# A change to a kernel

A Trainium2 kernel in raw Bass. Each change is traced through the code before it is run; then its result is given, and at the end why.

## The inputs

From the reference program:

~~~python
kernel_name = 'mk_adaln_d2_jaxref_r4_989a66'
~~~

The reference program's inputs, by name, type and shape:

~~~text
L0_attn_x: float32 [8, 1024, 256]
L0_attn_W_qkv: float32 [256, 768]
L0_attn_W_out: float32 [256, 256]
L0_ffn_w_gate: float32 [704, 256]
L0_ffn_w_up: float32 [704, 256]
L0_ffn_w_down: float32 [256, 704]
L0_c: float32 [8, 256]
L0_wmod: float32 [256, 1536]
L1_attn_W_in: float32 [1024, 256]
L1_attn_conv_w: float32 [512, 1, 4]
L1_attn_conv_b: float32 [512]
L1_attn_W_x: float32 [96, 512]
L1_attn_W_dt: float32 [512, 64]
L1_attn_b_dt: float32 [512]
L1_attn_log_A: float32 [512, 16]
L1_attn_D_param: float32 [512]
L1_attn_W_out: float32 [256, 512]
L1_attn_ln_w: float32 [256]
L1_attn_ln_b: float32 [256]
L1_ffn_base_W: float32 [256, 256]
L1_ffn_base_b: float32 [256]
L1_ffn_shared_A: float32 [16, 256]
L1_ffn_shared_B: float32 [256, 16]
L1_ffn_routed_A: float32 [6, 16, 256]
L1_ffn_routed_B: float32 [6, 256, 16]
L1_ffn_router_W: float32 [6, 256]
L1_ffn_router_b: float32 [6]
L1_c: float32 [8, 256]
L1_wmod: float32 [256, 1536]
~~~

## The kernel

This version passes the check below. Parts that the changes do not touch are left out, as marked.

~~~python
import math
from contextlib import ExitStack
import numpy as np
import concourse.bass as bass
from concourse import mybir
F32 = mybir.dt.float32
BF16 = mybir.dt.bfloat16
I32 = mybir.dt.int32
ALU = mybir.AluOpType
ACT = mybir.ActivationFunctionType
AX = mybir.AxisListType
P = 128
T, D = 1024, 256
KD = D // P
QT = T // P
NH, HD = 16, 16
CH = 512
# ... lines 18 to 21 left out
NPART = 3
NPROD = 6
NROW = NPROD * HD
EDGE = 64
NEDGE = T // EDGE
KROWS = NROW + 2 * NPART + NEDGE
MASKED = -1.0e30
# ... lines 29 to 60 left out
def pipeline(eng, step, total, unroll, first, lag):
    for s in range(total + lag):
        step(At(s // unroll, unroll, s % unroll), s < total, s)
def setup(nc, A, S, K):
    sems = []
    with ExitStack() as local:
        def sb(name, shape, dt=F32):
            return local.enter_context(nc.sbuf_tensor(name, shape, dt))
        def sem(name):
            sems.append(nc.alloc_semaphore(name=name))
            return sems[-1]
        B = A["L0_c"].shape[0]
        psT = [local.enter_context(nc.psum_tensor(f"psT{i}", [P, 512], F32)) for i in range(4)]
        psM = local.enter_context(nc.psum_tensor("psM", [B, 3, 512], F32))
        ct = sb("ct", [P, 2, KD, B])
        sct = sb("sct", [P, 2, KD, B])
        wmod = sb("wmod", [P, 2, KD, 6 * D])
        mod = sb("mod_sb", [B, 2, 6, D])
        sgn = sb("sgn", [B, 2, 2, D])
        c_in, w_in, silu_done, mm_done, mod_raw, mod_sgn, mod_abs, mod_done, mod_st = (
            sem(n) for n in ("c_in", "wmod_in", "silu_c", "mod_mm", "mod_raw", "mod_sgn", "mod_abs", "mod_done", "mod_st"))
        id_set, id_done, tr_done, ev_done = sem("id_set"), sem("id_done"), sem("col_tr"), sem("col_ev")
        alp = K["alp"]
        al, alr, edge = sb("al", [P, P]), sb("alr", [P, 2, P]), sb("edge", [P, 2, T], BF16)
        al_in, al_step, edge_set, ones = sem("al_in"), sem("al_step"), sem("edge_set"), sem("ones")
        block = local.enter_context(nc.Block())
        @block.sync
        def _(sp):
            with nc.allow_non_contiguous_dma(reason="a few thousand elements, once"):
                for l in range(2):
                    for k in range(KD):
                        sp.dma_start(ct[:, l, k, :], A[f"L{l}_c"][:, k * P:(k + 1) * P].rearrange("b p -> p b")).then_inc(c_in, 16)
            sp.dma_start(al[:, :], A["alibi"]).then_inc(al_in, 16)
            for l in range(2):
                sp.dma_start(wmod[:, l, :, :], A[f"L{l}_wmod"].rearrange("(k p) n -> p k n", p=P)).then_inc(w_in, 16)
            sp.wait_ge(mod_done, 4)
            sp.dma_start(S["mod"], mod[:, :, :, :]).then_inc(mod_st, 16)
            sp.wait_ge(ones, 2)
            sp.wait_ge(al_step, 5)
            sp.wait_ge(mod_st, 16)
        @block.gpsimd
        def _(pool):
            pool.memset(K["ident"][:, :], 0.0).then_inc(id_set, 1)
            pool.memset(K["ident_bf"][:, :], 0.0).then_inc(id_set, 1)
            pool.memset(K["mask_qk"][:, :], 0.0).then_inc(id_set, 1)
            pool.wait_ge(id_set, 3)
# ... lines 107 to 113 stand in the diff
            pool.affine_select(out=q_edge, in_=q_edge, compare_op=ALU.is_ge, fill=0.0,
                               base=own - EDGE, pattern=[[1, T]], channel_multiplier=-EDGE).then_inc(edge_set, 1)
            pool.affine_select(out=k_edge, in_=k_edge, compare_op=ALU.is_ge, fill=0.0,
                               base=own, pattern=[[1, T]], channel_multiplier=-EDGE).then_inc(edge_set, 1)
            pool.wait_ge(edge_set, 4)
            pool.affine_select(out=k_edge, in_=k_edge, compare_op=ALU.is_ge, fill=0.0,
                               base=EDGE - 1 - own, pattern=[[-1, T]], channel_multiplier=EDGE).then_inc(edge_set, 1)
            pool.wait_ge(id_done, 3)
        @block.scalar
        def _(act):
            act.wait_ge(c_in, 16 * 2 * KD)
            act.activation(sct[:, :, :, :], ct[:, :, :, :], ACT.Silu).then_inc(silu_done, 1)
            act.wait_ge(edge_set, 6)
            for i, rows in enumerate((K["QS"], K["KS"])):
                rows = rows[NROW:KROWS, :, :, :].rearrange("p g h t -> p (g h) t")
                act.activation(rows, edge[NROW:KROWS, i, :].unsqueeze(1).to_broadcast(rows.shape), ACT.Copy).then_inc(ones, 1)
        @block.tensor
        def _(pe):
            pe.wait_ge(silu_done, 1)
            pe.wait_ge(w_in, 32)
            pe.wait_ge(id_done, 1)
            for l in range(2):
                wait(pe, mod_raw, l)
                for n in range(3):
                    for k in range(KD):
                        last = pe.matmul(psM[:, n, :], sct[:, l, k, :], wmod[:, l, k, n * 512:(n + 1) * 512],
                                         start=(k == 0), stop=(k == KD - 1))
                last.then_inc(mm_done, 1)
            pe.wait_ge(mod_done, 4)
            j = 0
            for (l, v) in ((0, SA), (0, CA), (1, SB), (1, CB)):
                for k in range(KD):
                    if j >= 4:
                        pe.wait_ge(ev_done, j - 3)
                    pe.transpose(psT[j % 4][:, 0:B], mod[:, l, v, k * P:(k + 1) * P], K["ident"][0:B, 0:B]).then_inc(tr_done, 1)
                    j += 1
        @block.vector
        def _(dve):
            dve.memset(edge[:, 0, :], MASKED).then_inc(edge_set, 1)
            dve.memset(edge[:, 1, :], 1.0).then_inc(edge_set, 1)
            dve.wait_ge(edge_set, 5)
            dve.memset(edge[NROW:NROW + 2 * NPART, :, :], 1.0).then_inc(edge_set, 1)
# ... lines 156 to 165 left out
            for l in range(2):
# ... lines 167 to 171 left out
                dve.tensor_scalar(sgn[:, l, :, :], gates, 0.0, 2.0, ALU.is_ge, ALU.mult).then_inc(mod_sgn, 1)
# ... lines 173 to 177 left out
                dve.scalar_tensor_tensor(out=gates, in0=sgn[:, l, :, :], scalar=-1.0, in1=gates, op0=ALU.add, op1=ALU.mult).then_inc(mod_done, 1)
                dve.tensor_scalar(scales, scales, 1.0, None, ALU.add).then_inc(mod_done, 1)
# ... lines 180 to 186 left out
def load_unit(sp, S, K, g, b):
    for j in range(NPROD):
        for dst, parts, off in ((K["QS"], Q_PARTS, 0), (K["KS"], K_PARTS, D)):
# ... lines 190 to 192 left out
def project_qkv(nc, A, S, K):
    sems = []
    with ExitStack() as local:
        def sb(name, shape, dt=F32):
            return local.enter_context(nc.sbuf_tensor(name, shape, dt))
        def ps(name, shape, dt=F32):
# ... lines 199 to 215 left out
        part = sb("a_part", [P, 2, NPART, 4, CH], BF16)
# ... lines 217 to 234 left out
        def _(sp):
# ... lines 236 to 240 left out
            def step(f, g, c):
# ... lines 242 to 245 left out
                if f is not None and isinstance(f.base, int) and f.base == 0 and f.k == 1:
                    for g_ in range(NG):
                        for p in range(NPART):
                            sp.dma_start(K["KS"][NROW + p:NROW + p + 1, g_, :, :], K["alp"][g_ * HG * QT:(g_ + 1) * HG * QT, p, :]).then_inc(S["alp_put"], 16)
# ... lines 250 to 253 left out
                if c is not None:
# ... lines 255 to 257 left out
                    for p in range(NPART):
# ... lines 259 to 267 left out
        def _(dve):
# ... lines 269 to 273 left out
            def step(f, g, c):
                if g is not None:
# ... lines 276 to 279 left out
                    for k in range(KD):
                        last = dve.tensor_scalar(hT[:, sl, k, :], tp[:, k, :], K["ca0"][:, k, bass.ds(b, 1)],
                                                 K["sa0"][:, k, bass.ds(b, 1)], ALU.mult, ALU.add)
# ... lines 283 to 310 left out
        def _(pool):
            pool.wait_ge(half_set, 3)
            def step(f, g, c):
# ... lines 314 to 318 left out
                pool.tensor_tensor(rstd[:, sl, :], mv[:, sl, :, 1], eps[:, :], ALU.add).then_inc(rs_step, 1)
# ... lines 320 to 326 left out
        def _(act):
            act.wait_ge(ones_set, 4)
            def coarse(c, m):
                wait(act, qk_done, c.times(4, m + 1))
                act.activation(part[:, c.k % 2, 0, m, :], qk[:, m, :], ACT.Copy, scale=HD ** -0.5 if m < 2 else 1.0).then_inc(hi_done, 1)
# ... lines 332 to 334 left out
            def step(f, g, c):
# ... lines 336 to 343 left out
                if f is not None:
# ... lines 345 to 347 left out
                    for t in range(CT):
                        last = act.activation(xn[:, sl, t, :], x[:, sl, t, :], ACT.Identity,
                                              bias=nmr[:, sl, t:t + 1], scale=rstd[:, sl, t:t + 1])
# ... lines 351 to 359 left out
        def _(pe):
            pe.wait_ge(w_in, 16)
            def step(f, g, c):
                if g is not None:
# ... lines 364 to 366 left out
                    for t in range(CT):
                        for k in range(KD):
                            last = pe.transpose(tp[:, k, t * P:(t + 1) * P], xn[:, sl, t, k * P:(k + 1) * P], K["ident"][:, :])
                    last.then_inc(tr_done, 1)
                if c is not None:
                    sl = c.k % 2
                    wait(pe, hT_done, c.times(1, 1))
                    for m in range(4):
                        wait(pe, rest_done, c.times(4, m - 3))
                        for k in range(KD):
                            last = pe.matmul(qk[:, m, :], wqkv[:, k, m * P:(m + 1) * P], hT[:, sl, k, :],
                                             start=(k == 0), stop=(k == KD - 1))
                        last.then_inc(qk_done, 1)
                    wait(pe, v_done, c.times(1, 0))
                    for t in range(CT):
                        for k in range(KD):
                            last = pe.matmul(vp[:, t, :], hT[:, sl, k, t * P:(t + 1) * P], wqkv[:, k, 2 * D:3 * D],
                                             start=(k == 0), stop=(k == KD - 1))
                    last.then_inc(v_mm, 1)
            chunks(pe, step)
    release(nc, sems)
def bank_pieces(last):
    pieces = []
    for i in range(QT):
        W = (QT - i) * P
        parts = [(0, CH), (1, W - CH)] if W > CH else [(0, W)]
        for c, w in parts:
            n = HG // 2 if last and i == QT - 1 else CH // w
            pieces += [(i, c, range(h, h + n), w) for h in range(0, HG, n)]
    return pieces
def attend(nc, A, S, K):
    sems = []
    with ExitStack() as local:
        def sb(name, shape, dt=F32):
            return local.enter_context(nc.sbuf_tensor(name, shape, dt))
        def ps(name, shape, dt=F32):
            return local.enter_context(nc.psum_tensor(name, shape, dt))
        def sem(name):
            sems.append(nc.alloc_semaphore(name="b_" + name))
            return sems[-1]
        B = A["L0_attn_x"].shape[0]
        NQ = HG * QT
        total = B * NG
        R0 = NROW
        NDMA = 2 * NPROD + 1
        RING = 3
        QS, KS, V = K["QS"], K["KS"], K["V"]
        Pr = sb("b_P", [P, 2, HG, T])
        Ps = sb("b_Ps", [P, 2, HG, 2 * P])
        SMALL = QT - 2
        G = sb("b_G", [P, 2, NQ])
        Gc = sb("b_Gc", [P, 2, 2, NQ])
        MAXES, EXPS = bank_pieces(True), bank_pieces(False)
        NM, NE_ = len(MAXES), len(EXPS)
        assert NM % RING == 0 and NE_ + 1 == NM
        G_AT = 4
        gT = sb("b_gT", [NQ, 2, P])
        gp = sb("b_gp", [NQ, 2, NPART, P], BF16)
        gr = sb("b_gr", [NQ, 2, P])
        OT = sb("b_OT", [P, T])
        O = sb("b_O", [P, QT, D])
        rden = sb("b_rden", [P, QT, HG])
        pS = ps("b_pS", [P, RING, CH])
        pT = ps("b_pT", [P, RING, CH])
        pO = ps("b_pO", [P, T])
        s_in = S["unit_in"]
        alp_put = S["alp_put"]
        sems += s_in + [alp_put]
        s_mm, s_max, g_tr, g_ev, g_step, g_joined, gc_set, g_parts = (
            sem(n) for n in ("s_mm", "s_max", "g_tr", "g_ev", "g_step", "g_joined", "gc_set", "g_parts"))
        g_put = [sem(f"g_put{g}") for g in range(NG)]
        t_mm, p_done, p_masked, pv_done, passed = sem("t_mm"), sem("p_done"), sem("p_masked"), sem("pv_done"), sem("passed")
        oT_out, o_tr, r_done, o_done, o_st = sem("oT_out"), sem("o_tr"), sem("r_done"), sem("o_done"), [sem("o_st0"), sem("o_st1")]
        block = local.enter_context(nc.Block())
        def units(eng, step):
            def at(n):
                return At(n // NG, NG, n % NG) if n < total else None
            step(at(0), None)
            step(at(1), None)
            for u in range(total):
                step(at(u + 2), at(u))
        def is_first(u):
            return isinstance(u.base, int) and u.base == 0 and u.k == 0
        def joined_before(m, u):
            if m is not None:
                return None if is_first(m) else m.back(1)
            n = u.base * NG + u.k + 1
            return At(n // NG, NG, n % NG) if n < total else None
        def turned_before(u):
            return None if u is None or is_first(u) else u.back(1)
        LAST = At(B - 1, NG, NG - 1)
        def is_diagonal(piece):
            i, c, heads, w = piece
            return c * CH + w == (QT - i) * P
        DIAGONALS = [j for j in range(NE_) if is_diagonal(EXPS[j])]
        ND = len(DIAGONALS)
# ... lines 463 to 466 left out
        def _(sp):
            for half in range(2):
                sp.sem_inc(o_st[half], 16)
            def load(m):
                wait(sp, pv_done, m.times(QT, -QT * (NG - 1)))
                load_unit(sp, S, K, m.k % NG, m.over(NG))
            def put_maxima(m):
                g, sl = m.k % NG, m.k % 2
                wait(sp, g_parts, m.times(1, 1))
                for p in range(NPART):
                    sp.dma_start(QS[R0 + NPART + p:R0 + NPART + p + 1, g, :, :], gp[:, sl, p, :]).then_inc(g_put[g], 16)
# ... lines 478 to 497 left out
        def _(pool):
            def split(m):
                g, sl = m.k % NG, m.k % 2
                if not (isinstance(m.base, int) and m.base * NG + m.k < 2):
                    wait(pool, g_put[(m.k - 2) % NG], m.back(2).over(NG, 16 * NPART, 16 * NPART))
                wait_before(pool, g_ev, m.times(1, 1), passed)
                pool.tensor_copy(gp[:, sl, 0, :], gT[:, sl, :]).then_inc(g_step, 1)
                wait(pool, g_step, m.times(3, 1))
                pool.tensor_tensor(gr[:, sl, :], gT[:, sl, :], gp[:, sl, 0, :], ALU.subtract).then_inc(g_step, 1)
                wait_before(pool, g_step, m.times(3, 2), passed)
                pool.tensor_copy(gp[:, sl, 1, :], gr[:, sl, :]).then_inc(g_step, 1)
                wait(pool, g_step, m.times(3, 3))
                pool.tensor_tensor(gp[:, sl, 2, :], gr[:, sl, :], gp[:, sl, 1, :], ALU.subtract).then_inc(g_parts, 1)
            def drop_masked(u, j):
                i, c, heads, w = EXPS[j]
                t = Ps[:, i - SMALL, :, :] if i >= SMALL else Pr[:, i % 2, :, :]
                own = t[:, heads[0]:heads[-1] + 1, c * CH + w - P:c * CH + w]
                wait_before(pool, p_done, u.times(NE_, j + 1), passed)
                pool.affine_select(out=own, in_=own, compare_op=ALU.is_ge, fill=0.0,
                                   base=0, pattern=[[0, len(heads)], [-1, P]], channel_multiplier=1).then_inc(p_masked, 1)
            def step(m, u):
                joined = joined_before(m, u)
                for j in range(NE_):
                    if j == G_AT and joined is not None:
                        split(joined)
                    if u is not None and j in DIAGONALS:
                        drop_masked(u, j)
            units(pool, step)
        @block.tensor
        def _(pe):
            pe.wait_ge(alp_put, 16 * NPART * NG)
            def scores(u, j):
                g, (i, c, heads, w) = u.k % NG, EXPS[j]
                kt = QT - 1 - i
                place = j if j < G_AT else j + 1
                wait(pe, p_done, u.times(NE_, sum((r if r < G_AT else r + 1) <= place - RING for r in range(NE_)) if place >= RING else j - RING + 1))
                if place == G_AT % RING:
                    wait(pe, g_ev, u.times(1, 1))
                if place == G_AT + RING:
                    after = 2 if not isinstance(u.base, int) or u.base * NG + u.k + 1 < total else 1
                    wait(pe, g_ev, u.times(1, after))
                for n, h in enumerate(heads):
                    p = pT[:, place % RING, n * w:(n + 1) * w]
                    last = pe.matmul(p, KS[0:KROWS, g, h, kt * P:(kt + 1) * P], QS[0:KROWS, g, h, c * CH:c * CH + w], start=True, stop=True)
                last.then_inc(t_mm, 1)
            def scores_for_max(m, j):
                g, (qt, c, heads, w) = m.k % NG, MAXES[j]
                wait(pe, s_max, m.times(NM, j - RING + 1))
# ... lines 546 to 554 stand in the diff
                if c == 0:
                    wait(pe, p_masked, u.times(ND, sum(EXPS[j][0] <= i for j in DIAGONALS)))
                    if i == 0:
                        wait(pe, o_done, u.times(1, 0))
                w = min(CH, (kt + 1) * P - c * CH)
                for h in range(HG):
                    last = pe.matmul(pO[h * VW:(h + 1) * VW, c * CH:c * CH + w], V[:, g, kt, h * VW:(h + 1) * VW],
                                     weights(i, h, c, w), start=(i == 0), stop=(i == QT - 1), skip_group_check=True)
                if (c + 1) * CH >= (kt + 1) * P:
                    last.then_inc(pv_done, 1)
            def turn_maxima(m, u):
                wait(pe, g_joined, m.times(1, 1))
                if u is not None:
                    wait(pe, p_done, u.times(NE_, G_AT - RING + 1))
                pe.transpose(pT[0:NQ, G_AT % RING, 0:P], G[:, m.k % 2, :], K["ident"][:, :]).then_inc(g_tr, 1)
            def turn(u):
                wait(pe, oT_out, u.times(1, 1))
                for t in range(QT):
                    last = pe.transpose(pO[:, t * P:(t + 1) * P], OT[:, t * P:(t + 1) * P], K["ident"][:, :])
                last.then_inc(o_tr, 1)
            VALUES = {12: (0, 0), 14: (0, 1), 18: (1, 0), 20: (1, 1), 24: (2, 0), 25: (2, 1), 29: (3, 0), 30: (3, 1), 33: (4, 0)}
            LATE_VALUES = {0: 5, 1: 6, 2: 7}
            def step(m, u):
                turned, joined = turned_before(u), joined_before(m, u)
                if m is not None:
                    wait(pe, s_in[m.k % NG], m.over(NG, 16 * NDMA, 16 * NDMA))
                if u is not None:
                    wait(pe, g_put[u.k % NG], u.over(NG, 16 * NPART, 16 * NPART))
                for j in range(NM):
                    if j == G_AT and joined is not None:
                        turn_maxima(joined, u)
                    if u is not None and j < NE_:
                        scores(u, j)
                    if m is not None:
                        scores_for_max(m, j)
                    if turned is not None and j in LATE_VALUES:
                        values(turned, LATE_VALUES[j], 0)
                    if turned is not None and j == 6:
                        turn(turned)
                    if u is not None and j in VALUES:
                        values(u, *VALUES[j])
            units(pe, step)
# ... lines 597 to 599 left out
        @block.scalar
        def _(act):
            def lift(u):
                wait(act, pv_done, u.times(QT, QT))
                wait(act, o_tr, u.times(1, 0))
                act.activation(OT[:, :], pO[:, :], ACT.Copy).then_inc(oT_out, 1)
            def lift_maxima(m):
                wait(act, g_tr, m.times(1, 1))
                wait(act, g_parts, m.times(1, -1))
                act.activation(gT[:, m.k % 2, :], pT[0:NQ, G_AT % RING, 0:P], ACT.Copy).then_inc(g_ev, 1)
            def step(m, u):
                turned, joined = turned_before(u), joined_before(m, u)
                for j in range(NE_):
                    if j == G_AT:
                        if turned is not None:
                            lift(turned)
                        if joined is not None:
                            lift_maxima(joined)
                    if u is not None:
                        i, c, heads, w = EXPS[j]
                        place = j if j < G_AT else j + 1
                        wait(act, t_mm, u.times(NE_, j + 1))
                        t = Ps[:, i - SMALL, :, :] if i >= SMALL else Pr[:, i % 2, :, :]
                        act.activation(t[:, heads[0]:heads[-1] + 1, c * CH:c * CH + w],
                                       pT[:, place % RING, 0:len(heads) * w].rearrange("p (h w) -> p h w", w=w), ACT.Exp).then_inc(p_done, 1)
            units(act, step)
            lift(LAST)
        @block.vector
        def _(dve):
            dve.memset(Gc[:, :, :, :], -MASKED).then_inc(gc_set, 1)
            dve.wait_ge(gc_set, 1)
            def normalise(u):
                g = u.k % NG
                o = pO[:, :].rearrange("p (t h c) -> p t h c", h=HG, c=VW)
                wait(dve, o_tr, u.times(1, 1))
                dve.reciprocal(rden[:, :, :], o[:, :, :, HD]).then_inc(r_done, 1)
                wait(dve, r_done, u.times(1, 1))
                if g % 2 == 0:
                    wait(dve, o_st[g // 2], u.over(NG, 16, 16))
                dve.tensor_tensor(O[:, :, g * HG * HD:(g + 1) * HG * HD].rearrange("p t (h c) -> p t h c", h=HG), o[:, :, :, 0:HD],
                                  rden[:, :, :].unsqueeze(3).to_broadcast([P, QT, HG, HD]), ALU.mult).then_inc(o_done, 1)
            def step(m, u):
                turned = turned_before(u)
# ... lines 643 to 651 stand in the diff
                    wait(dve, s_max, m.times(NM, NM))
                    wait(dve, g_tr, m.times(1, -1))
                    dve.tensor_tensor(G[:, m.k % 2, :], Gc[:, m.k % 2, 0, :], Gc[:, m.k % 2, 1, :], ALU.min).then_inc(g_joined, 1)
            units(dve, step)
            normalise(LAST)
    release(nc, sems)
FB = 16
FF = 704
KF = -(-FF // P)
FR = FF - (KF - 1) * P
ROUND = 1.5 * 2.0 ** 22
DOWN = 1.0 - 2.0 ** -23
EXPONENT = 0x7F800000
def blocks(t):
    return t.rearrange("p (b e) -> p b e", e=FB)
def spread(s, n):
    return s.unsqueeze(2).to_broadcast([s.shape[0], n // FB, FB])
def prepare(nc, A, S, K):
    sems = []
    with ExitStack() as local:
        def sb(name, shape, dt=F32):
            return local.enter_context(nc.sbuf_tensor("w_" + name, shape, dt))
        def sem(name):
            sems.append(nc.alloc_semaphore(name="w_" + name))
            return sems[-1]
        gate, up, down = sb("gate", [P, KF, D]), sb("up", [P, KF, D]), sb("down", [P, KD, FF])
        w_in, w_x, w_dt = sb("win", [P, 8, D]), sb("wx", [96, 512]), sb("wdt", [P, 4, 64])
        w_out, base, acat = sb("wout", [P, KD, 512]), sb("base", [P, KD, D]), sb("acat", [118, D])
        bcat = sb("bcat", [P, KD, 7, 16])
        W = max(KF * D, KD * FF)
        amax, scale, inv = sb("amax", [P, W // FB]), sb("scale", [P, W // FB]), sb("inv", [P, W // FB])
        v, e = sb("v", [P, W]), sb("e", [P, W])
        psT = [local.enter_context(nc.psum_tensor(f"w_psT{i}", [P, 512], F32)) for i in range(8)]
        ffn_in, turn_in, pads, q_step, q_done, tr, ev, bias_in = (sem(n) for n in ("ffn_in", "turn_in", "pads", "q_step", "q_done", "tr", "ev", "bias_in"))
        turns = []
        for r in range(8):
            for k in range(KD):
                if r < MD:
                    dst = K["w_inT"][:, k, r * P:(r + 1) * P]
                else:
                    dst = K["w_inT"][:, k, DN:2 * DN].rearrange("p (i m q) -> p m i q", m=MD, q=QB)[:, r - MD, :, :]
                turns.append((w_in[:, r, k * P:(k + 1) * P], dst))
        for k in range(4):
# ... lines 695 to 707 left out
        for n, w in enumerate((gate, up)):
# ... lines 709 to 741 left out
        def _(pe):
            pe.wait_ge(turn_in, 16 * (14 + KD * NQB))
            for j, (src, dst) in enumerate(turns):
# ... lines 745 to 749 left out
                pe.transpose(psT[j % 8][0:cols, 0:rows], src, K["ident"][0:rows, 0:rows]).then_inc(tr, 1)
        @block.scalar
        def _(act):
            for j, (src, dst) in enumerate(turns):
# ... lines 754 to 765 left out
        def _(dve):
# ... lines 767 to 774 left out
            for w, n in ((gate, KF * D), (up, KF * D), (down, KD * FF)):
                w = w[:, :, :].rearrange("p r k -> p (r k)")
                m = n // FB
                chained(dve.tensor_reduce(amax[:, 0:m], blocks(w), AX.X, ALU.max, apply_absolute_value=True))
                chained(dve.tensor_scalar(scale[:, 0:m], amax[:, 0:m], 1.0 / 6.0, 1e-12, ALU.mult, ALU.max))
                chained(dve.reciprocal(inv[:, 0:m], scale[:, 0:m]))
# ... lines 781 to 784 left out
                chained(dve.tensor_tensor(v[:, 0:n], v[:, 0:n], e[:, 0:n], ALU.add))
                chained(dve.tensor_tensor(v[:, 0:n], v[:, 0:n], e[:, 0:n], ALU.subtract))
                dve.tensor_tensor(blocks(w), blocks(v[:, 0:n]), spread(scale[:, 0:m], n), ALU.mult).then_inc(q_done, 1)
# ... lines 788 to 790 left out
def feed_forward(nc, A, S, K):
    sems = []
    with ExitStack() as local:
        def sb(name, shape, dt=F32):
            return local.enter_context(nc.sbuf_tensor("c_" + name, shape, dt))
# ... lines 796 to 801 left out
        total, U, FIRST = B * QT, 2 * QT, 12
# ... lines 803 to 828 left out
        def row(at, v):
            return mrow[:, at.k // QT % 2, v - GA, :]
# ... lines 831 to 836 left out
        def _(sp):
            sp.dma_start(w_o[:, :, :], A["L0_attn_W_out"].rearrange("(k p) n -> p k n", p=P)).then_inc(w_in, 16)
            def load(n):
                if n.k % QT == 0:
                    wait(sp, h_done, n.times(1, -QT))
                    sp.dma_start(mrow[:, n.k // QT % 2, :, :].rearrange("p v d -> p (v d)"),
                                 S["mod"][bass.ds(n.over(QT), 1), 0, GA:GB, :].rearrange("b v d -> b (v d)").to_broadcast([P, 3 * D])).then_inc(m_in[n.k // QT % 2], 16)
# ... lines 844 to 847 left out
            def step(a, e, n_, d, b, h_, q, c, o_):
                if a is not None:
# ... lines 850 to 855 left out
                    if a.k % QT == 2:
                        m = a.back(2)
                        wait(sp, x2_d, m.times(1, -QT))
                        sp.dma_start(gbrow[:, m.k // QT % 2, :], S["mod"][bass.ds(m.over(QT), 1), 0, GB, :].to_broadcast([P, D])).then_inc(gb_in[m.k // QT % 2], 16)
# ... lines 860 to 866 left out
        def _(pe):
            pe.wait_ge(w_in, 16)
            def step(a, e, n_, d, b, h_, q, c, o_):
# ... lines 870 to 873 left out
                if a is not None:
                    wait(pe, t_in[a.k % 4], a.over(4, 32, 32))
                    for k in range(KD):
                        last = pe.transpose(p_tr[:, 0, k, :], o[:, a.k % OS, k * P:(k + 1) * P], K["ident"][:, :])
                    last.then_inc(o_tr, 1)
                if b is not None:
                    wait(pe, xq_d, b.times(1, 1))
                    for k in range(KD):
                        last = pe.transpose(p_tr[:, 1, k, :], xq[:, b.k % 4, k * P:(k + 1) * P], K["ident"][:, :])
                    last.then_inc(q_tr, 1)
                if c is not None:
                    wait(pe, hq_d, c.times(1, 1))
                    wait(pe, hqT_d, c.times(1, 0))
                    for k in range(KF):
                        w = P if k < KF - 1 else FR
                        last = pe.transpose(p_hT[0:w, k // 4, k % 4 * P:k % 4 * P + P], hq[:, c.k % 4, k * P:k * P + w], K["ident"][:, :])
# ... lines 890 to 913 left out
        def _(act):
            act.wait_ge(half_s, 4)
            def step(a, e, n_, d, b, h_, q, c, o_):
# ... lines 917 to 929 left out
                if n_ is not None:
                    wait(act, rs_done, n_.times(1, 1))
                    wait(act, h_step, n_.times(1, -1))
                    act.activation(xn[:, n_.k % 2, :], x[:, n_.k % XS, :], ACT.Identity, bias=nmr[:, n_.k % 2, :], scale=rstd[:, n_.k % 2, :]).then_inc(xn_done, 1)
# ... lines 934 to 939 left out
                if h_ is not None:
                    wait(act, he_d, h_.times(1, 1))
                    act.activation(he[:, h_.k % 2, :], he[:, h_.k % 2, :], ACT.Relu, bias=floor[:, :], scale=ROUND).then_inc(hm_d, 1)
            run(act, step)
        @block.gpsimd
        def _(pool):
# ... lines 946 to 948 left out
            def step(a, e, n_, d, b, h_, q, c, o_):
# ... lines 950 to 953 left out
                if n_ is not None:
# ... lines 955 to 959 left out
                    pool.tensor_tensor(h[:, sl, :], h[:, sl, :], row(n_, SB), ALU.add).then_inc(h_done, 1)
                if d is not None:
                    sl = d.k % 2
                    wait(pool, xm_d, d.times(1, 1))
                    pool.tensor_tensor(xv[:, sl, :], xv[:, sl, :], xe[:, sl, :], ALU.add).then_inc(xt_d, 1)
# ... lines 965 to 969 left out
                if o_ is not None:
                    wait(pool, og_d, o_.times(1, 1))
                    pool.tensor_tensor(x[:, o_.k % XS, :], x[:, o_.k % XS, :], out_g[:, o_.k % 2, :], ALU.add).then_inc(x2_d, 1)
                if e is not None:
# ... lines 974 to 976 left out
                    pool.tensor_tensor(rstd[:, sl, :], mv[:, sl, 1:2], eps[:, :], ALU.add).then_inc(rs_step, 1)
# ... lines 978 to 982 left out
                if a is not None:
                    wait(pool, gated_d, a.times(1, 1))
                    pool.tensor_tensor(x[:, a.k % XS, :], x[:, a.k % XS, :], gated[:, a.k % 2, :], ALU.add).then_inc(x1_done, 1)
            run(pool, step)
        @block.vector
        def _(dve):
            def step(a, e, n_, d, b, h_, q, c, o_):
                sa, se, sd, sh, so = (0 if t is None else t.k % 2 for t in (a, e, d, h_, o_))
                if d is not None:
                    wait(dve, h_done, d.times(1, 1))
                    dve.tensor_reduce(xa[:, sd, :], blocks(h[:, sd, :]), AX.X, ALU.max, apply_absolute_value=True).then_inc(xa_d, 1)
# ... lines 994 to 1000 left out
                if h_ is not None:
                    wait(dve, hh_d, h_.times(1, 1))
                    dve.tensor_reduce(ha[:, sh, :], blocks(hh[:, sh, :]), AX.X, ALU.max, apply_absolute_value=True).then_inc(ha_d, 1)
# ... lines 1004 to 1034 left out
                if o_ is not None:
                    wait(dve, gb_in[o_.k // QT % 2], o_.over(2 * QT, 16, 16))
                    wait(dve, dn_mm, o_.times(1, 1))
                    wait(dve, x2_d, o_.times(1, -1))
                    dve.tensor_tensor(out_g[:, so, :], p_dn[:, :], gbrow[:, o_.k // QT % 2, :], ALU.mult).then_inc(og_d, 1)
# ... lines 1040 to 1042 left out
                if a is not None:
                    wait(dve, m_in[a.k // QT % 2], a.over(2 * QT, 16, 16))
# ... lines 1045 to 1051 left out
                if h_ is not None:
                    wait(dve, hm_d, h_.times(1, 1))
                    dve.scalar_tensor_tensor(out=hv[:, sh, :], in0=he[:, sh, :], scalar=ROUND, in1=hv[:, sh, :], op0=ALU.add, op1=ALU.add).then_inc(ht_d, 1)
# ... lines 1055 to 1071 left out
def state_space(nc, A, S, K):
    sems = []
    with ExitStack() as local:
        def sb(name, shape, dt=F32):
            return local.enter_context(nc.sbuf_tensor("d_" + name, shape, dt))
# ... lines 1077 to 1114 left out
        def row(at, v, n=CT):
# ... lines 1116 to 1193 left out
        def _(pe):
# ... lines 1195 to 1231 left out
            def output(e, j):
# ... lines 1233 to 1239 left out
                for t in (2 * j, 2 * j + 1):
                    p = pf[:, t % 2 * D:t % 2 * D + D]
                    pe.matmul(p, K["ident"][:, :], h1e[:, t, :], start=True, stop=False)
# ... lines 1243 to 1252 left out
            def turn(f, k):
                wait(pe, xn2, f.times(1, 1))
                p = bank(f, TR + k)
                for t in range(CT):
                    last = pe.transpose(p[:, t * P:(t + 1) * P], x[:, t, k * P:(k + 1) * P], K["ident"][:, :])
# ... lines 1258 to 1292 left out
        def _(act):
# ... lines 1294 to 1296 left out
            def step_decay(c, n, m):
# ... lines 1298 to 1300 left out
                act.activation(dA[:, m % 2, :], dt[:, c.k % 2, m, :], ACT.Exp, scale=decay[:, m, n:n + 1]).then_inc(dA_d, 1)
# ... lines 1302 to 1324 left out
            def normalise(f, j, tiles):
# ... lines 1326 to 1331 left out
                for t in tiles:
                    last = act.activation(x[:, t, :], src[:, t, :], ACT.Identity, bias=nmr[:, j, t:t + 1], scale=rstd[:, j, t:t + 1])
# ... lines 1334 to 1338 left out
            def turned(f, k):
                wait(act, front_mm, f.times(NF, 0))
                act.activation(xnT[:, k, :], bank(f, TR + k), ACT.Identity, bias=ln_b[:, k, :], scale=ln_w[:, k, :]).then_inc(act_read, 1)
# ... lines 1342 to 1379 left out
            def below(q, m):
# ... lines 1381 to 1384 left out
                act.activation(dt[:, q.k % 2, m, :], p, ACT.Relu, bias=b_dt[:, m, :], scale=-1.0).then_inc(act_read, 1)
            def grow(q):
                d = dt[:, q.k % 2, :, :]
                wait(act, act_read, q.times(NF, DT + MD))
                act.activation(d, d, ACT.Exp, bias=v_max[:, :], scale=-1.0).then_inc(exp_d, 1)
            def step_size(q):
                d = dt[:, q.k % 2, :, :]
                wait(act, exp_d, q.times(1, 1))
                act.activation(d, d, ACT.Ln, bias=growth[:, :], scale=GROWTH).then_inc(dt_d, 1)
# ... lines 1394 to 1409 left out
        def _(pool):
# ... lines 1411 to 1432 left out
            def scale_bias(f, j):
                wait(pool, stat, f.times(4, 2 * j + 2))
                wait(pool, xn1 if j == 0 else xn2, f.times(1, 0))
                pool.tensor_tensor(rstd[:, j, :], mv[:, j, :, 1], eps[:, :], ALU.add).then_inc(rs_step, 1)
# ... lines 1437 to 1441 left out
            def shift(f):
# ... lines 1443 to 1446 left out
                pool.tensor_tensor(h1[:, :, :], x[:, :, :], row(f, SA), ALU.add).then_inc(h1_d, 1)
# ... lines 1448 to 1452 left out
            def finish(e):
                wait(pool, e_in, e.times(32, 32))
                wait(pool, ag_d, e.times(2, 2))
                pool.tensor_tensor(x2e[:, :, :], x2e[:, :, :], h1e[:, :, :], ALU.add).then_inc(x3_d, 1)
# ... lines 1457 to 1459 left out
        def _(dve):
            for t, value in ((half, -0.5), (eps, EPS), (minus, -1.0), (growth, GROWTH), (v_max, V_MAX)):
                dve.memset(t[:, :], value).then_inc(const, 1)
            for i in range(3):
                dve.tensor_copy(pick[32 * i:32 * i + 32, :], K["ident_bf"][0:32, 0:32]).then_inc(const, 1)
            for i in range(NQB):
                dve.tensor_copy(eye[i * QB:(i + 1) * QB, :], K["ident"][0:QB, 0:QB]).then_inc(const, 1)
            dve.wait_ge(w_in, 16 * 7)
            dve.wait_ge(const, 9 + NQB)
            dve.tensor_scalar(b_dt[:, :, :], b_dt[:, :, :], -1.0, V_MAX, ALU.mult, ALU.add).then_inc(const, 1)
            for m in range(MD):
                dve.tensor_scalar(diag[:, m, :], eye[:, :], Dp[:, m, :], None, ALU.mult).then_inc(const, 1)
                for j in range(TAPS):
                    dve.tensor_scalar(cdiag[:, m, j, :], K["ident"][:, :], conv_w[:, m, j:j + 1], None, ALU.mult).then_inc(const, 1)
# ... lines 1474 to 1476 left out
            def scan(c, e, n):
# ... lines 1478 to 1483 left out
                for m in range(MD):
# ... lines 1485 to 1488 left out
                    dve.tensor_tensor_scan(h[:, n % HS, m, :], dA[:, m % 2, :], dBu[:, n % 2, m, :], start, ALU.mult, ALU.add).then_inc(scanned, 1)
# ... lines 1490 to 1553 left out
def experts(nc, A, S, K):
    sems = []
    with ExitStack() as local:
        def sb(name, shape, dt=F32):
            return local.enter_context(nc.sbuf_tensor("e_" + name, shape, dt))
# ... lines 1559 to 1610 left out
        def _(pe):
            def step(f, g_, d, c):
                if c is not None:
                    wait(pe, hw_d, 2 * c + 2)
                    wait(pe, hwT_d, c)
                    for t in range(CT):
                        last = pe.transpose(p_hw[0:NHW, t * P:(t + 1) * P], hw[:, c % 2, t, :], K["ident"][:, :])
                    last.then_inc(hw_tr, 1)
                if g_ is not None:
                    wait(pe, xn_d, g_ + 1)
                    wait(pe, hT_d, g_)
                    for k in range(KD):
                        for t in range(CT):
                            last = pe.transpose(p_tr[:, k, t * P:(t + 1) * P], xn[:, g_ % 2, t, k * P:(k + 1) * P], K["ident"][:, :])
# ... lines 1625 to 1642 left out
        def _(act):
            def step(f, g_, d, c):
# ... lines 1645 to 1651 left out
                if f is not None:
# ... lines 1653 to 1655 left out
                    for t in range(CT):
                        last = act.activation(xn[:, sl, t, :], x[:, f % XS, t, :], ACT.Identity, bias=nmr[:, sl, t:t + 1], scale=rstd[:, sl, t:t + 1])
# ... lines 1658 to 1660 left out
        def _(pool):
            pool.wait_ge(const, 8)
            def step(f, g_, d, c):
                if f is not None:
# ... lines 1665 to 1667 left out
                    pool.tensor_tensor(rstd[:, sl, :], mv[:, sl, :, 1], eps[:, :], ALU.add).then_inc(rs_step, 1)
# ... lines 1669 to 1673 left out
                if c is not None:
                    wait(pool, og_d, c + 1)
                    pool.tensor_tensor(x[:, c % XS, :, :], x[:, c % XS, :, :], og[:, c % 2, :, :], ALU.add).then_inc(out_d, 1)
            chunks(step)
        @block.vector
        def _(dve):
# ... lines 1680 to 1688 left out
            def step(f, g_, d, c):
# ... lines 1690 to 1700 left out
                if d is not None:
                    wait(dve, a_mm, d + 1)
                    wait(dve, ex_d, d)
                    dve.tensor_tensor(lg[:, :, :], p_a[:, d % 2, :, NA:NA + NE], rb[:, :].unsqueeze(1).to_broadcast([P, CT, NE]), ALU.add).then_inc(soft, 1)
# ... lines 1705 to 1707 left out
                    dve.tensor_reduce(mx[:, :], lg[:, :, :], AX.X, ALU.max).then_inc(soft, 1)
# ... lines 1709 to 1721 left out
                if d is not None:
                    wait(dve, ex_d, d + 1)
                    picked(dve.tensor_reduce(sm[:, :], ex[:, d % 2, :, :], AX.X, ALU.add))
# ... lines 1725 to 1728 left out
                if g_ is not None:
# ... lines 1730 to 1732 left out
                    dve.tensor_scalar(hT[:, g_ % HS_, 0, :], p_tr[:, 0, :], K["cb1"][:, 0, b:b + 1], K["sb1"][:, 0, b:b + 1], ALU.mult, ALU.add)
                if d is not None:
                    pick_wait()
                    for t in range(CT):
                        last = dve.max(top[:, t, :], g[:, t, :])
                    picked(last)
                    pick_wait()
                    picked(dve.tensor_copy(pair[:, :, 0:2], top[:, :, 0:2]))
                if g_ is not None:
                    dve.tensor_scalar(hT[:, g_ % HS_, 1, :], p_tr[:, 1, :], K["cb1"][:, 1, b:b + 1], K["sb1"][:, 1, b:b + 1], ALU.mult, ALU.add).then_inc(hT_d, 1)
                if d is not None:
                    pick_wait()
                    for t in range(CT):
                        last = dve.match_replace(rep[:, t, :], pair[:, t, :], g[:, t, :], 0.0)
                    picked(last)
                    pick_wait()
                    picked(dve.tensor_tensor(w[:, :, :], g[:, :, 0:NE], rep[:, :, 0:NE], ALU.subtract))
                    pick_wait()
                    picked(dve.tensor_reduce(wsum[:, :], w[:, :, :], AX.X, ALU.add))
                    pick_wait()
                    picked(dve.tensor_scalar(wsum[:, :], wsum[:, :], 1e-6, None, ALU.add))
                    pick_wait()
                    picked(dve.reciprocal(wsum[:, :], wsum[:, :]))
                    pick_wait()
                    picked(dve.tensor_tensor(w[:, :, :], w[:, :, :], tiles(wsum[:, :], NE), ALU.mult))
                    pick_wait()
                    dve.tensor_tensor(hw[:, d % 2, :, RK:NA].rearrange("p t (e r) -> p t e r", r=RK), p_a[:, d % 2, :, RK:NA].rearrange("p t (e r) -> p t e r", r=RK),
                                      w[:, :, :].unsqueeze(3).to_broadcast([P, CT, NE, RK]), ALU.mult).then_inc(hw_d, 1)
                if c is not None:
                    wait(dve, g_in[c // 2 % GS], c // 2 // GS * 16 + 16)
                    wait(dve, o_mm, c + 1)
                    wait(dve, out_d, c - 1)
                    dve.tensor_tensor(og[:, c % 2, :, :], p_o[:, :, :], gate[:, c // 2 % GS, :].unsqueeze(1).to_broadcast([P, CT, D]), ALU.mult).then_inc(og_d, 1)
            chunks(step)
    release(nc, sems)
INPUTS = ["L0_attn_x", "L0_attn_W_qkv", "L0_attn_W_out", "L0_ffn_w_gate", "L0_ffn_w_up", "L0_ffn_w_down", "L0_c", "L0_wmod",
          "L1_attn_W_in", "L1_attn_conv_w", "L1_attn_conv_b", "L1_attn_W_x", "L1_attn_W_dt", "L1_attn_b_dt", "L1_attn_log_A",
          "L1_attn_D_param", "L1_attn_W_out", "L1_attn_ln_w", "L1_attn_ln_b", "L1_ffn_base_W", "L1_ffn_base_b", "L1_ffn_shared_A",
          "L1_ffn_shared_B", "L1_ffn_routed_A", "L1_ffn_routed_B", "L1_ffn_router_W", "L1_ffn_router_b", "L1_c", "L1_wmod"]
def build(nc, A, out):
    B = A["L0_attn_x"].shape[0]
    S = {"out": out.rearrange("b t d -> (b t) d")}
    for name, shape, dt in (("mod", [B, 2, 6, D], F32), ("parts", [NPART, 2 * D, B * T], BF16), ("v", [B * T, NH * VW], F32),
                            ("o", [B * T, D], F32), ("x2", [B * T, D], F32), ("x3", [B * T, D], F32), ("r", [B * T, D], F32), ("bs", [NS, B * T], F32)):
        S[name] = nc.dram_tensor("scratch_" + name, shape, dt, kind="Internal").ap()
# ... lines 1778 to 1784 stand in the diff
            S["unit_in"] = [nc.alloc_semaphore(name=f"unit_in{g}") for g in range(NG)]
            S["alp_put"] = nc.alloc_semaphore(name="alp_put")
            setup(nc, A, S, K)
            project_qkv(nc, A, S, K)
            attend(nc, A, S, K)
        K.update(kept(ctx, {"w_inT": ([P, KD, 2 * DN], F32), "w_xT": ([P, MD, DR + 2 * NS], F32), "w_dtT": ([DR, DN], F32), "w_outT": ([P, MD, D], F32),
                            "baseT": ([P, KD, D], F32), "acatT": ([P, KD, NA + NE], F32), "bcatT": ([NHW, D], F32)}))
        with ExitStack() as first:
            K.update(kept(first, {"guT": ([P, KD, 2 * FF], F32), "downT": ([P, KF, D], F32)}))
            prepare(nc, A, S, K)
            feed_forward(nc, A, S, K)
        state_space(nc, A, S, K)
        experts(nc, A, S, K)
def alibi_rows():
    slopes = np.array([2.0 ** (-8.0 * (h + 1) / NH) for h in range(NH)], dtype=np.float32).astype(np.float64)
    return (-slopes[:, None] * (np.arange(T) - T // 2)[None, :]).reshape(NH * QT, P).astype(np.float32)
def kernel(**inputs):
    import numpy as _np
    import concourse.bacc as _bacc
    from concourse import mybir as _mybir
    from concourse.bass_utils import run_bass_kernel_spmd as _run
    nc = _bacc.Bacc("TRN2", target_bir_lowering=False, num_devices=1)
    given = {name: _np.ascontiguousarray(inputs[name]) for name in INPUTS}
    shape = given["L0_attn_x"].shape
    given["alibi"] = alibi_rows()
    arrays, A = {}, {}
    for name, a in given.items():
        arrays[f"in_{name}_dram"] = a
        A[name] = nc.dram_tensor(f"in_{name}_dram", a.shape, _mybir.dt.from_np(a.dtype), kind="ExternalInput").ap()
    out = nc.dram_tensor("out_0_dram", shape, _mybir.dt.float32, kind="ExternalOutput").ap()
    build(nc, A, out)
    r = _run(nc, [arrays], core_ids=[0])
    return r.results[0]["out_0_dram"]
~~~

## The check

Each version is built for the chip and then run in the instruction-level simulator with its race detector on. The run must end, and the outputs must be finite and agree with the reference within bounds. A version can fail by a data race, a semaphore race, a deadlock, NaN or inf, wrong values, a read of memory that it has not written, or a refusal by the build. The simulator fills memory that was never written with NaN and refuses most reads of bytes that still belong to an earlier tile. The race detector takes semaphore waits and drains, with what follows from them, as order. Queue order serves between TensorE's matmuls and transposes, except in the row-tile case below; on another engine it does not order a compute instruction's write after an earlier compute instruction's read, whatever the distance. It also counts as data races, when nothing orders them, two engines on one PSUM bank and 32-partition quadrant, reads included; two matmuls from different row tiles of one tiling mode into one bank and quadrant; and two Pool instructions in which different Q7 cores both read or both write the same 16 partitions, the cores being counted from each operand's start partition. A wait on an engine's compute instruction covers its earlier compute instructions. Most reads of SBUF or PSUM bytes last written under another tensor's name are refused, padding included.

## Change 1, to the kernel above

~~~diff
--- before.py
+++ after.py
@@ -107,7 +107,7 @@
             for t in ("ident", "ident_bf"):
                 pool.affine_select(out=K[t][:, :], in_=K[t][:, :], compare_op=ALU.not_equal, fill=1.0,
                                    base=0, pattern=[[-1, P]], channel_multiplier=1).then_inc(id_done, 1)
-            pool.affine_select(out=K["mask_qk"][:, :], in_=K["mask_qk"][:, :], compare_op=ALU.is_ge, fill=MASKED,
+            pool.affine_select(out=K["mask_qk"][:, 0:P], in_=K["mask_qk"][:, 0:P], compare_op=ALU.is_ge, fill=MASKED,
                                base=0, pattern=[[1, P]], channel_multiplier=-1).then_inc(id_done, 1)
             q_edge, k_edge, own = edge[:, 0, :], edge[:, 1, :], (NROW + 2 * NPART) * EDGE
             pool.wait_ge(edge_set, 2)
@@ -546,9 +546,7 @@
                 first = qt * P + c * CH
                 for n, h in enumerate(heads):
                     p = pS[:, j % RING, n * w:(n + 1) * w]
-                    last = pe.matmul(p, QS[0:R0 + NPART, g, h, qt * P:(qt + 1) * P], KS[0:R0 + NPART, g, h, first:first + w], start=True, stop=(c > 0))
-                    if c == 0:
-                        last = pe.matmul(p[:, 0:P], K["ident_bf"][:, :], K["mask_qk"][:, :], start=False, stop=True)
+                    last = pe.matmul(p, QS[0:R0 + NPART, g, h, qt * P:(qt + 1) * P], KS[0:R0 + NPART, g, h, first:first + w], start=True, stop=True)
                 last.then_inc(s_mm, 1)
             def values(u, i, c):
                 g, kt = u.k % NG, QT - 1 - i
@@ -643,9 +641,15 @@
                 for j, (qt, c, heads, w) in enumerate(MAXES):
                     if m is not None:
                         wait(dve, s_mm, m.times(NM, j + 1))
-                        dve.tensor_reduce(Gc[:, m.k % 2, c, :].rearrange("p (h t) -> p h t", t=QT)[:, heads[0]:heads[-1] + 1, qt],
-                                          pS[:, j % RING, 0:len(heads) * w].rearrange("p (h w) -> p h w", w=w),
-                                          AX.X, ALU.max, negate=True).then_inc(s_max, 1)
+                        maxima = Gc[:, m.k % 2, c, :].rearrange("p (h t) -> p h t", t=QT)
+                        if c == 0:
+                            for n, h in enumerate(heads):
+                                last = dve.tensor_tensor_reduce(out=pS[:, j % RING, n * w:(n + 1) * w], in0=pS[:, j % RING, n * w:(n + 1) * w], in1=K["mask_qk"][:, 0:w],
+                                                                scale=-1.0, scalar=-MASKED, op0=ALU.add, op1=ALU.min, accum_out=maxima[:, h, qt:qt + 1])
+                        else:
+                            last = dve.tensor_reduce(maxima[:, heads[0]:heads[-1] + 1, qt], pS[:, j % RING, 0:len(heads) * w].rearrange("p (h w) -> p h w", w=w),
+                                                     AX.X, ALU.max, negate=True)
+                        last.then_inc(s_max, 1)
                     if j == 8 and turned is not None:
                         normalise(turned)
                 if m is not None:
@@ -1778,7 +1782,7 @@
     with ExitStack() as ctx:
         def kept(stack, shapes):
             return {n: stack.enter_context(nc.sbuf_tensor(n, shape, dt)) for n, (shape, dt) in shapes.items()}
-        K = kept(ctx, {"ident": ([P, P], F32), "ident_bf": ([P, P], BF16), "mask_qk": ([P, P], BF16),
+        K = kept(ctx, {"ident": ([P, P], F32), "ident_bf": ([P, P], BF16), "mask_qk": ([P, CH], F32),
                        "sa0": ([P, KD, B], F32), "ca0": ([P, KD, B], F32), "sb1": ([P, KD, B], F32), "cb1": ([P, KD, B], F32)})
         with ExitStack() as rows:
             K.update(kept(rows, {"QS": ([P, NG, HG, T], BF16), "KS": ([P, NG, HG, T], BF16), "V": ([P, NG, QT, HG * VW], F32), "alp": ([P, NPART, P], BF16)}))
~~~

### Trace

1. The diff, hunk by hunk.
 - Hunk 1 (`setup`, Pool): the third `affine_select` now touches `K["mask_qk"][:, 0:P]`, with the same `id_done` increment.
 - Hunk 2 (`attend`, PE): the second matmul, `ident_bf` by `mask_qk`, is removed. The score matmul now always has `stop=True`. Touches `pS` banks and `s_mm`.
 - Hunk 3 (`attend`, DVE): for c == 0 there is one `tensor_tensor_reduce` per head, in place in `pS`, with `mask_qk[:, 0:w]` as second input and `accum_out` into a column of `Gc`. For c == 1 the old `tensor_reduce` stays. One `s_max` increment per piece.
 - Hunk 4 (`build`): `mask_qk` goes from [P, P] BF16 to [P, CH] F32, 256 to 2048 bytes a partition.

2. Is every byte of the larger mask written? `pool.memset(K["mask_qk"][:, :], 0.0)` covers all 512 columns, and `pool.wait_ge(id_set, 3)` stands before the selects. The select on columns 0:128 computes col - p, keeps 0 where that is >= 0, and fills -1e30 below the diagonal. Its pattern `[[1, P]]` has 128 entries and matches the new slice; columns 128:512 remain 0. `id_done` still reaches 3, which `pool.wait_ge(id_done, 3)` needs. The bytes are complete.

3. Does DVE read the mask before Pool finishes it? Pool waits for `id_done` 3 inside `setup`'s block, and `project_qkv` runs as a whole block between that and `attend`. The new reader is DVE rather than PE, but the wait closes Pool's stream in `setup`, and the later blocks start after that one ends. The buffer belongs to `ctx`, which stays open through all phases, so its name and address stay the same. No missing order appears here.

4. Piece sizes. With HG = 4, NG = 4 and QT = 8, `bank_pieces(True)` gives: qt 0: W = 1024, four c=0 pieces of w=512 and four c=1; qt 1: four and four (w=384); qt 2: four and two (w=256, two heads); qt 3: four and one (w=128, four heads); qt 4: four of 512; qt 5: four of 384; qt 6: two of 256 with two heads; qt 7: two of 128 with two heads, because `last` halves the heads. The sum is 8+8+6+5+4+4+2+2 = 39, and 39 % 3 == 0 agrees with the assertion `NM % RING == 0`. `EXPS` has 38, agreeing with `NE_ + 1 == NM`. Mask slices 0:w use w of 512, 384, 256 or 128, all within 512.

5. Is the mask aligned with the keys? For c == 0, `first = qt * P`, so columns 0:128 of each head are the diagonal block and the mask applies there; the rest receives 0. For c == 1 the keys start 512 later and need no mask. In a qt 6 piece, head n occupies `n*w:(n+1)*w`, and each head has its own instruction with the mask restarted at column 0. The alignment holds.

6. Arithmetic. The operands ask for (in0 + in1) times -1, then a minimum seeded with `scalar=-MASKED` = 1e30. Masked entries become about 1e30 and visible ones -s, so the minimum is -max(s). The old form was a maximum with `negate=True`, hence the same sign. The join uses `ALU.min`, and `Gc` starts at `-MASKED` by `dve.memset(Gc...)`, so unwritten c=1 columns for qt >= 4 are neutral. 1e30 is finite in fp32. The builder's exact definition of scale and seed is not printed; the operands fit the reading in which scale precedes op1. The Trainium skill does not say otherwise.

7. Are the operands legal? in0 is PSUM fp32 and in1 is SBUF fp32, one PSUM tensor input. The Trainium skill's page "PSUM — Partial Sum Buffer" says a VectorE instruction given two PSUM tensors reads the second as zeros; only one is given. Its rule that VectorE writes to PSUM be 4-byte is met by the F32 `pS`. Shapes are [128, w] for in0, in1 and out, and [128, 1] for `accum_out`. Can the cross-quadrant hang apply? It needs two SBUF tensor inputs, and here there is one, with all operands starting at partition 0.

8. `pS` ordering. The DVE now writes `pS`, which is new. Could PE overwrite the slot while DVE writes? For piece j, PE waits `s_max` at `m.times(NM, j - RING + 1)`; for m = 0, j = 3 that is 1, covering piece 0 in the same slot. For j = 20 it is 18, covering piece 17, also slot 2. For m = 1, j = 0 it is 39 - 2 = 37, covering pieces 0..36 of unit 0; piece 36 used slot 0. At j = 38 of unit 1 it is 39 + 36 = 75, covering piece 35 of that unit, slot 2. DVE waits `s_mm` at j + 1 before touching the slot. A DVE write after DVE's own read three pieces earlier is ordered through `s_max`, PE and `s_mm`, not through queue order.

9. Several heads in one piece: at qt 7 two reduces write columns 0:128 and 128:256 of one bank. These are disjoint bytes of one engine, and neither reads the other's columns. Only the last increments `s_max`, and its completion covers the earlier head. Other engines stay out of the bank until then: each of the three slots is 512 fp32, exactly one 2 KiB bank, and PE waits as in step 8.

10. Written bits. Every score matmul has `start=True` and is a one-matmul group. For two heads in a bank the second clears the first's bits but not its data, as the PSUM page states. No later matmul without `start` lands there, so DVE's values cannot be accumulated on, and removing the mask matmul leaves no open group.

11. `Gc` reuse: can an `accum_out` for unit m overwrite column data that the join of m - 2 still reads, DVE queue order giving no protection? In step m - 1 PE ran `turn_maxima(m - 2)` at j == 4, waiting `g_joined` at m - 1, so join m - 2 was complete. PE's matmuls of unit m follow that, and DVE's `wait(dve, s_mm, m.times(NM, j + 1))` carries the order. For m = 2 this is `turn_maxima` of unit 0 in step(at(1), None). The read of fresh columns by the join follows `wait(dve, s_max, m.times(NM, NM))`, which is on completion.

12. Counts: `s_mm` and `s_max` still gain 39 each per unit. `last` is bound in both branches, so no wait starves. With `m` None the block is skipped, as is the use of `maxima`.

13. Space: growth is 1792 bytes a partition. In `attend` the printed buffers come to QS, KS and Pr 98304, V 16384, and roughly 26 to 30 KiB of others, far below 208 KiB. `mask_qk` also lives during `state_space` and `experts`, whose allocations are left out, so those totals cannot be formed.

14. Weighing: no race, lost wait or illegal operand has been found. The riskiest access is the in-place PSUM write by DVE, closed by `wait(pe, s_max, m.times(NM, j - RING + 1))` and the `s_mm` wait. What remains is the builder's handling of the new instruction and the unseen space total. The forecast is a pass.

Verdict before the run: it passes the check (chance of passing: 77 in 100).

### Result

The version passed the check. It also gave the right result on a Trainium2 chip.

## Why change 1 passed

A near version failed with a data race:

~~~text
RaceCondition: Single-core race (core 0)
WRITE(b_masked) without proper synchronization with prior op WRITE(b_masked) which is DVE instruction #325, but this WRITE is only synchronized with DVE instructions through #324.
Prior Instruction I-14758 : DVE TENSOR_TENSOR_REDUCE_ADD_MIN wait:S[b_s_mm]>=1 out=[dt.float32@b_masked_set:[[1024, 128], [1, 512]], dt.float32@b_Gc_set:[[128, 128], [1, 1]]] in=[dt.float32@b_pS_set:[[1536, 128], [1, 512]], dt.float32@mask_qk_set:[[512, 128], [1, 512]], 1000000000000000000000000000000, -1] isa_opcode=174 verify=True op_name=TENSOR_TENSOR_REDUCE_ADD_MIN rd1_en=True subdim=0 shape=CustomDveShape.TTSS imm2=0.0 row=1 perf_max=0 stateful=False 
[cut]
~~~

From that version to this one:

~~~diff
--- before.py
+++ after.py
@@ -415,5 +415,4 @@
         Ps = sb("b_Ps", [P, 2, HG, 2 * P])
         SMALL = QT - 2
-        masked = sb("b_masked", [P, 2, CH])
         G = sb("b_G", [P, 2, NQ])
         Gc = sb("b_Gc", [P, 2, 2, NQ])
@@ -646,5 +645,5 @@
                         if c == 0:
                             for n, h in enumerate(heads):
-                                last = dve.tensor_tensor_reduce(out=masked[:, j % 2, 0:w], in0=pS[:, j % RING, n * w:(n + 1) * w], in1=K["mask_qk"][:, 0:w],
+                                last = dve.tensor_tensor_reduce(out=pS[:, j % RING, n * w:(n + 1) * w], in0=pS[:, j % RING, n * w:(n + 1) * w], in1=K["mask_qk"][:, 0:w],
                                                                 scale=-1.0, scalar=-MASKED, op0=ALU.add, op1=ALU.min, accum_out=maxima[:, h, qt:qt + 1])
                         else:
~~~

The easiest place to break was the elementwise output that `tensor_tensor_reduce` must write besides `accum_out`. DVE queue order does not protect a reused destination in the checker; the near version's message shows this for a write after a write.

That version wrote `masked[:, j % 2, 0:w]`. The named prior instruction waits `S[b_s_mm]>=1`, so it is piece 0 of the first unit. The other write is cut off; likely it is piece 2, which reuses slot 0. For piece 2 PE's `wait(pe, s_max, m.times(NM, j - RING + 1))` asks for 0, so its `s_mm` says nothing about piece 0, and the later write was synchronized only through #324, not #325.

In the passing version the output is `pS[:, j % RING, n * w:(n + 1) * w]`. That slot returns only at piece j + 3. PE must first see `s_max` at 1 for piece 3, and DVE then waits for `s_mm` at 4, so a semaphore chain covers the earlier write. Heads in one piece use disjoint columns, and each instruction overwrites exactly the elements it reads. PE stays out of the bank until the last head's `s_max`. The rule on queue order comes from the check and the message; the chain comes from the code.

The trace in hindsight. The forecast was right. Step 8 decided it: it followed the reuse of a `pS` slot through `s_max`, PE and `s_mm`, and said that queue order does not supply the order. Its values 1, 18, 37 and 75 recount correctly, as do the 39 pieces of step 4. Step 6 guessed the order of scale and minimum; the result settles that the values agree. Step 13 left the later phases' space open because their allocations are left out; the build's acceptance settles it. The HG and NG of step 4 also stand on left-out lines; the message's `b_Gc_set` row of 128 elements supports HG = 4.

To carry over. When a reduce gains an elementwise output nobody needs, check where that output lands: its slot must come round only after a semaphore chain or an explicit drain covering the previous write, here the chain of the three-slot `pS` ring and not a two-slot scratch.
